# A change to a kernel

A Trainium2 kernel in Tile for eight cores. Each change is traced through the code before it is run; then its result is given, and at the end why.

## The inputs

From the reference program:

~~~python
kernel_name = 'mk_sandwich_d1_jaxref_r8_cbb9bd'
_drawn_inputs = setup_float32
def setup_float32(seed: int=0):
    np.random.seed(seed)
    _w = jnp.asarray
    def _L0_attn_setup():
        import jax, jax.numpy as jnp
        import numpy as np
        B, S, E, H = (2, 256, 512, 32)
        D = E // H
        ROPE_BASE = 10000.0
        MASK_VAL = -66504.0
        def _rope(x, cos, sin):
            x1, x2 = jnp.split(x, 2, axis=-1)
            return jnp.concatenate([x1 * cos - x2 * sin, x2 * cos + x1 * sin], axis=-1)
        key = jax.random.key(0)
        k1, k2, k3, k4, k5 = jax.random.split(key, 5)
        return {'hidden_states': jax.random.normal(k1, (B, S, E), dtype=jnp.float32), 'qkv_w': jax.random.normal(k2, (E, 3 * E), dtype=jnp.float32) * 0.02, 'qkv_b': jax.random.normal(k3, (3 * E,), dtype=jnp.float32) * 0.02, 'out_w': jax.random.normal(k4, (E, E), dtype=jnp.float32) * 0.02, 'out_b': jax.random.normal(k5, (E,), dtype=jnp.float32) * 0.02}
    _L0_attn_in = _L0_attn_setup()
    def _L0_ffn_setup():
        import jax, jax.numpy as jnp
        import numpy as np
        H = 512
        I = 256
        E = 16
        TOPK = 4
        SI = 256
        key = jax.random.key(0)
        ks = jax.random.split(key, 9)
        s = 0.02
        return {'hidden_states': jax.random.normal(ks[0], (2, 256, H), dtype=jnp.float32), 'gate_w': jax.random.normal(ks[1], (E, H), dtype=jnp.float32) * s, 'bias': jnp.zeros((E,), dtype=jnp.float32), 'Wg': jax.random.normal(ks[2], (E, I, H), dtype=jnp.float32) * s, 'Wu': jax.random.normal(ks[3], (E, I, H), dtype=jnp.float32) * s, 'Wd': jax.random.normal(ks[4], (E, H, I), dtype=jnp.float32) * s, 'Sg': jax.random.normal(ks[5], (SI, H), dtype=jnp.float32) * s, 'Su': jax.random.normal(ks[6], (SI, H), dtype=jnp.float32) * s, 'Sd': jax.random.normal(ks[7], (H, SI), dtype=jnp.float32) * s}
    _L0_ffn_in = _L0_ffn_setup()
    _d = {'L0_attn_hidden_states': _L0_attn_in['hidden_states'], 'L0_attn_qkv_w': _L0_attn_in['qkv_w'], 'L0_attn_qkv_b': _L0_attn_in['qkv_b'], 'L0_attn_out_w': _L0_attn_in['out_w'], 'L0_attn_out_b': _L0_attn_in['out_b'], 'L0_ffn_gate_w': _L0_ffn_in['gate_w'], 'L0_ffn_bias': _L0_ffn_in['bias'], 'L0_ffn_Wg': _L0_ffn_in['Wg'], 'L0_ffn_Wu': _L0_ffn_in['Wu'], 'L0_ffn_Wd': _L0_ffn_in['Wd'], 'L0_ffn_Sg': _L0_ffn_in['Sg'], 'L0_ffn_Su': _L0_ffn_in['Su'], 'L0_ffn_Sd': _L0_ffn_in['Sd']}
    _x0 = _d['L0_attn_hidden_states']
    _d['L0_attn_hidden_states'] = jax.random.normal(jax.random.fold_in(jax.random.key(0), 1), (2, 512, 512), dtype=_x0.dtype)
    del _x0
    return _d
def setup_float32(seed=0):
    import zlib
    import numpy as np
    out = dict(_drawn_inputs(seed))
    spreads = {'L0_ffn_bias': (0.0, 0.1)}
    factors = {}
    for name, (base, spread) in spreads.items():
        noise = np.random.default_rng([zlib.crc32(name.encode()), seed]).standard_normal(out[name].shape)
        drawn = base * np.exp(spread * noise) if base else spread * noise
        out[name] = jnp.asarray(drawn.astype(out[name].dtype))
    for name, factor in factors.items():
        out[name] = (out[name] * factor).astype(out[name].dtype)
    return out
def setup_inputs():
    return {k: jnp.asarray(v).astype(jnp.bfloat16) for k, v in setup_float32(0).items()}
~~~

## The kernel

This version passes the check below. Lines that stand in the diff are not repeated here, as marked.

~~~python
import numpy as np
import ml_dtypes
from concourse import mybir
import concourse.bass as bass
AF = mybir.ActivationFunctionType
ALU = mybir.AluOpType
AX = mybir.AxisListType
BF = mybir.dt.bfloat16
F32 = mybir.dt.float32
ALL = ("core_a", "core_b", "hbm")
GROUPS = [list(range(8))]
def input_shard_spec():
    return {
        "L0_ffn_Wg": (ALL, None, None),
        "L0_ffn_Wu": (ALL, None, None),
        "L0_ffn_Wd": (ALL, None, None),
    }
def _consts():
    bf = ml_dtypes.bfloat16
# ... lines 20 to 43 stand in the diff
    x = ins["L0_attn_hidden_states"]
    Wqkv, bqkv = ins["L0_attn_qkv_w"], ins["L0_attn_qkv_b"]
    Wo, bo = ins["L0_attn_out_w"], ins["L0_attn_out_b"]
    gate_w, gbias = ins["L0_ffn_gate_w"], ins["L0_ffn_bias"]
# ... lines 48 to 189 stand in the diff
                    ps = bigt()
                    for u in range(2):
                        r = r0 + 32 * u
                        T.matmul(ps[:, u, 0:n], lhsT=qS[r:r + 32, hb, 128 * i:128 * i + 128], rhs=kF[r:r + 32, hb, 0:n],
                                 start=True, stop=False)
                    for u in range(2):
# ... lines 196 to 293 stand in the diff
            y = smt((64, 512), tag="tok")
# ... lines 295 to 329 stand in the diff
                T.matmul(lg[:], lhsT=hT[:, k, :], rhs=gwT[:, k, :], start=(k == 0), stop=False)
            for k in range(4):
                T.matmul(lg[:], lhsT=lT[:, k, :], rhs=gwT[:, k, :], start=False, stop=(k == 3))
            th = dp.tile([64, 16], F32, name="th")
            A.activation(out=th[:], in_=lg[:], func=AF.Tanh, scale=0.5)
            sg = dp.tile([64, 16], F32, name="sg")
            V.tensor_scalar(out=sg[:], in0=th[:], scalar1=0.5, scalar2=0.5, op0=ALU.mult, op1=ALU.add)
            sc = dp.tile([64, 16], F32, name="sc")
            V.tensor_tensor(out=sc[:], in0=sg[:], in1=gb[:], op=ALU.add)
            m8 = dp.tile([64, 8], F32, name="m8")
            V.max(out=m8[:], in_=sc[:])
            sm4 = dp.tile([64, 1], F32, name="sm4")
            V.reduce_sum(out=sm4[:], in_=m8[:, 0:4], axis=AX.X)
            V.tensor_scalar(out=sm4[:], in0=sm4[:], scalar1=1e-20, scalar2=None, op0=ALU.add)
            ri = dp.tile([64, 1], F32, name="ri")
            V.reciprocal(out=ri[:], in_=sm4[:])
            m4 = dp.tile([64, 8], F32, name="m4")
            V.tensor_copy(out=m4[:, 0:4], in_=m8[:, 0:4])
            V.tensor_copy(out=m4[:, 4:8], in_=m8[:, 0:1].to_broadcast([64, 4]))
            rp = dp.tile([64, 16], F32, name="rp")
            V.match_replace(out=rp[:], in_to_replace=m4[:], in_values=sc[:], imm_value=1e30)
            pk = dp.tile([64, 16], F32, name="pk")
            V.tensor_scalar(out=pk[:], in0=rp[:], scalar1=1e29, scalar2=ri[:, 0:1], op0=ALU.is_ge, op1=ALU.mult)
            cw = dp.tile([64, 16], BF, name="cw")
            V.tensor_tensor(out=cw[:], in0=pk[:], in1=sc[:], op=ALU.mult)
            cp = smt((16, 64), BF, tag="tok")
# ... lines 356 to 425 stand in the diff
                cc.wait_inc(recv, inc, acquire=[fin[:]])
# ... lines 427 to 442 stand in the diff
~~~

## The check

Each version is built for the chip and then run in the instruction-level simulator with its race detector on. The run must end, and the outputs must be finite and agree with the reference within bounds. A version can fail by a data race, a semaphore race, a deadlock, NaN or inf, wrong values, a read of memory that it has not written, or a refusal by the build. The simulator fills memory that was never written with NaN and refuses most reads of bytes that still belong to an earlier tile. Tile gives a tile its slot at its first write; tiles of one tag take their slots in the order in which the code first writes them, while other ready work may be reordered; a deadlock over slots is found when the kernel is built.

## Change 1, to the kernel above

~~~diff
--- before.py
+++ after.py
@@ -20,24 +20,28 @@
     ident = np.eye(128, dtype=np.float32)
     p = np.arange(128)
     mask = np.where(p[None, :] > p[:, None], -66504.0, 0.0)
-    comb = ((p[:, None] // 32 == p[None, :] // 32) & (p[None, :] % 32 < 16)
-            & (p[:, None] % 16 == p[None, :] % 32))
     row0 = np.zeros((128, 128))
     row0[0, :] = 1.0
-    cb = np.concatenate([ident, mask, comb, row0], axis=1).astype(bf)
+    keep = (p[None, :] >= p[:, None]).astype(np.float32)
+    ind = (p[:, None] // 32 == np.arange(4)[None, :]).astype(np.float32)
+    d = p % 32
+    mats = []
+    for hb in range(2):
+        head = 4 * hb + p // 32
+        spread = ((p[:, None] == (16 * head + d)[None, :]) & (d < 16)[None, :]).astype(np.float32)
+        src = np.where(d < 8, 16 * head + d + 8, 16 * head + d - 8)
+        turn = ((p[:, None] == src[None, :]) & (d < 16)[None, :]) * np.where(d < 8, -1.0, 1.0)[None, :]
+        mats += [spread, turn]
+    cb = np.concatenate([ident, mask, row0, keep] + mats + [ind], axis=1).astype(bf)
     half = 8
     inv = (1.0 / np.float32(10000.0) ** (np.arange(half, dtype=np.float32) / np.float32(half))).astype(np.float32)
     ang = np.arange(512, dtype=np.float32)[:, None] * inv[None, :]
     cos, sin = np.cos(ang).T, np.sin(ang).T
-    tab = np.zeros((128, 513), dtype=np.float32)
-    for r in range(128):
-        c = r % 32
-        tab[r, :512] = 0.5 * (cos[c % 8] if c < 16 else sin[c % 8] * (-1.0 if c < 24 else 1.0))
-    tab[:, 512] = np.where(p % 32 == 16, -1.0, 0.0)
-    sel = np.zeros((2, 256))
-    sel[0, :128] = 1.0
-    sel[1, 128:] = 1.0
-    return cb, tab.astype(np.float32), sel.astype(bf)
+    tab = np.zeros((128, 1025), dtype=np.float32)
+    tab[:, 0:512] = 0.5 * cos[p % 8]
+    tab[:, 512:1024] = 0.5 * sin[p % 8]
+    tab[:, 1024] = np.where(p % 32 == 16, -1.0, 0.0)
+    return cb, tab.astype(np.float32)
 def kernel(tc, ins, outs):
     nc = tc.nc
     V, A, P, T = nc.vector, nc.scalar, nc.gpsimd, nc.tensor
@@ -48,142 +52,177 @@
     Wg, Wu, Wd = ins["L0_ffn_Wg"], ins["L0_ffn_Wu"], ins["L0_ffn_Wd"]
     Sg, Su, Sd = ins["L0_ffn_Sg"], ins["L0_ffn_Su"], ins["L0_ffn_Sd"]
     out = outs[0]
-    cb_np, tab_np, sel_np = _consts()
+    cb_np, tab_np = _consts()
     cb_d = nc.inline_tensor(cb_np, name="cbf")
     tab_d = nc.inline_tensor(tab_np, name="tabf")
-    sel_d = nc.inline_tensor(sel_np, name="self")
     pid_s = nc.sync.partition_id()
-    pid_a = nc.scalar.partition_id()
     b4 = nc.sync.snap((pid_s // 4) * 4)
     own = nc.sync.snap(pid_s)
-    hg_a = nc.scalar.snap((pid_a % 4) * 128)
+    hg = nc.sync.snap((pid_s % 4) * 128)
     with tc.sbuf_pool(name="w", bufs=1) as wp, tc.sbuf_pool(name="k", bufs=1) as kp, \
             tc.sbuf_pool(name="d", bufs=2) as dp, tc.psum_pool(name="big", bufs=2) as big, \
-            tc.psum_pool(name="sm", bufs=2) as sm:
+            tc.psum_pool(name="sm", bufs=1) as sm:
         def bigt():
             return big.tile([128, 2, 512], F32, name="bigt")
         def smt(shape=(128, 512), dt=F32, tag="att"):
             return sm.tile(list(shape), dt, name="ps_" + tag, tag=tag, bufs=2 if tag == "att" else 1)
-        cb = wp.tile([128, 512], BF, name="cb")
-        tab = wp.tile([128, 513], F32, name="tab")
-        sel = wp.tile([2, 256], BF, name="sel")
-        xb = wp.tile([128, 4, 512], BF, name="xb")
+        cb = wp.tile([128, 1028], BF, name="cb")
+        tab = wp.tile([128, 1025], F32, name="tab")
+        xx = wp.tile([128, 8, 512], BF, name="xx", tag="rf0")
+        xb, xn = xx[:, 0:4, :], xx[:, 4:8, :]
         wq = wp.tile([128, 4, 3, 128], BF, name="wq")
         bq = wp.tile([1, 3, 128], BF, name="bq")
+        wgu = wp.tile([128, 2, 2, 2, 512], BF, name="wgu", tag="rf1")
+        wgn, wun = wgu[:, 0], wgu[:, 1]
+        wdn = wp.tile([128, 2, 4, 256], BF, name="wdn")
+        wo = wp.tile([128, 4, 512], BF, name="wo")
+        bo_s = wp.tile([128, 512], BF, name="bo_s")
+        xo = wp.tile([64, 2, 512], BF, name="xo")
+        gw = wp.tile([16, 512], BF, name="gw")
+        gb = wp.tile([64, 16], BF, name="gb")
+        sdn = wp.tile([128, 4, 256], BF, name="sdn")
+        nc.scalar.dma_start(out=cb[:], in_=cb_d[:])
+        nc.scalar.dma_start(out=tab[:], in_=tab_d[:])
         xr = x.rearrange("b (q p) e -> p (b q) e", p=128)
         for q in range(4):
             nc.sync.dma_start(out=xb[:, q, :], in_=xr[:, bass.ds(b4 + q, 1), :])
         wr = Wqkv.rearrange("(k p) (s c) -> p k s c", p=128, s=3)
         br = bqkv.rearrange("(o s c) -> o s c", o=1, s=3)
         for s in range(3):
-            nc.scalar.dma_start(out=wq[:, :, s, :], in_=wr[:, :, s, bass.ds(hg_a, 128)])
-        nc.scalar.dma_start(out=bq[:], in_=br[:, :, bass.ds(hg_a, 128)])
-        nc.gpsimd.dma_start(out=cb[:], in_=cb_d[:])
-        nc.gpsimd.dma_start(out=tab[:], in_=tab_d[:])
-        nc.gpsimd.dma_start(out=sel[:], in_=sel_d[:])
-        ident, mask, comb, row0 = cb[:, 0:128], cb[:, 128:256], cb[:, 256:384], cb[:, 384:512]
-        ones = wp.tile([1, 128], BF, name="ones")
-        V.memset(ones[:], 1.0)
-        mh = wp.tile([128, 4], F32, name="mh")
-        V.memset(mh[:], -0.5)
-        wo = wp.tile([128, 4, 512], BF, name="wo")
+            nc.sync.dma_start(out=wq[:, :, s, :], in_=wr[:, :, s, bass.ds(hg, 128)])
+        nc.sync.dma_start(out=bq[:], in_=br[:, :, bass.ds(hg, 128)])
+        for e in range(2):
+            nc.sync.dma_start(out=wgn[:, e], in_=Wg[e].rearrange("(i p) h -> p i h", p=128))
+            nc.sync.dma_start(out=wun[:, e], in_=Wu[e].rearrange("(i p) h -> p i h", p=128))
+            nc.sync.dma_start(out=wdn[:, e], in_=Wd[e].rearrange("(k p) i -> p k i", p=128))
+        V.memset(bo_s[:], 0.0)
         nc.sync.dma_start(out=wo[:], in_=Wo.rearrange("(k p) n -> p k n", p=128))
-        bo_s = wp.tile([128, 512], BF, name="bo_s")
-        P.memset(bo_s[:], 0.0)
         nc.sync.dma_start(out=bo_s[0:1, :], in_=bo.rearrange("(o c) -> o c", o=1))
-        xo = wp.tile([64, 2, 512], BF, name="xo")
         xor = x.rearrange("b (h s j) e -> b j h s e", h=2, s=8)
         for b in range(2):
             for h in range(2):
                 nc.sync.dma_start(out=xo[32 * b:32 * b + 32, h, :], in_=xor[b, :, h, bass.ds(own, 1), :])
-        gw = wp.tile([16, 512], BF, name="gw")
         nc.sync.dma_start(out=gw[:], in_=gate_w[:, :])
-        gb = wp.tile([64, 16], BF, name="gb")
         nc.sync.dma_start(out=gb[:], in_=gbias[:].partition_broadcast(64))
-        wgn = wp.tile([128, 2, 2, 512], BF, name="wgn")
-        wun = wp.tile([128, 2, 2, 512], BF, name="wun")
-        wdn = wp.tile([128, 2, 4, 256], BF, name="wdn")
-        sgn = wp.tile([128, 2, 512], BF, name="sgn")
-        sun = wp.tile([128, 2, 512], BF, name="sun")
-        sdn = wp.tile([128, 4, 256], BF, name="sdn")
-        nc.sync.dma_start(out=wgn[:], in_=Wg.rearrange("e (i p) h -> p e i h", p=128))
-        nc.sync.dma_start(out=wun[:], in_=Wu.rearrange("e (i p) h -> p e i h", p=128))
-        nc.sync.dma_start(out=wdn[:], in_=Wd.rearrange("e (k p) i -> p e k i", p=128))
-        nc.sync.dma_start(out=sgn[:], in_=Sg.rearrange("(i p) h -> p i h", p=128))
-        nc.sync.dma_start(out=sun[:], in_=Su.rearrange("(i p) h -> p i h", p=128))
         nc.sync.dma_start(out=sdn[:], in_=Sd.rearrange("(k p) i -> p k i", p=128))
-        def ln_stats(src_list, n, name):
-            p = src_list[0].shape[0]
-            st = kp.tile([p, n, 6], F32, name=name + "_st")
-            mv = kp.tile([p, n, 2], F32, name=name + "_mv")
-            ve = kp.tile([p, n], F32, name=name + "_ve")
-            rs = kp.tile([p, n], F32, name=name + "_rs")
-            for i, s in enumerate(src_list):
-                V.bn_stats(out=st[:, i, :], in_=s)
-                V.bn_aggr(out=mv[:, i, :], in_=st[:, i, :])
-            V.tensor_scalar(out=ve[:], in0=mv[:, :, 1], scalar1=1e-5, scalar2=None, op0=ALU.add)
-            P.tensor_tensor(out=rs[:], in0=ve[:], in1=mh[:p, :n], op=ALU.pow)
+        ident, mask, row0, keep = (cb[:, 128 * i:128 * i + 128] for i in range(4))
+        spread = (cb[:, 512:640], cb[:, 768:896])
+        turn = (cb[:, 640:768], cb[:, 896:1024])
+        ind = cb[:, 1024:1028]
+        ones = wp.tile([1, 128], BF, name="ones")
+        V.memset(ones[:], 1.0)
+        mh = wp.tile([128, 1], F32, name="mh")
+        V.memset(mh[:], -0.5)
+        warm = wp.tile([128, 512], BF, name="warm", tag="cwb0")
+        V.memset(warm[:], 0.0)
+        wps = smt(tag="tok")
+        for _ in range(12):
+            T.matmul(wps[:], lhsT=warm[:, 0:128], rhs=warm[:], start=True, stop=True)
+        def ln_stats(src, name):
+            p = src.shape[0]
+            st = kp.tile([p, 6], F32, name=name + "_st")
+            mv = kp.tile([p, 2], F32, name=name + "_mv")
+            rs = kp.tile([p, 1], F32, name=name + "_rs")
+            ve = kp.tile([p, 1], F32, name=name + "_ve")
+            V.bn_stats(out=st[:], in_=src)
+            V.bn_aggr(out=mv[:], in_=st[:])
+            V.tensor_scalar(out=ve[:], in0=mv[:, 1:2], scalar1=1e-5, scalar2=None, op0=ALU.add)
+            P.tensor_tensor(out=rs[:], in0=ve[:], in1=mh[:p, :], op=ALU.pow)
             return mv, rs
-        xn = wp.tile([128, 4, 512], BF, name="xn")
-        xnT = wp.tile([128, 4, 512], BF, name="xnT")
-        for qq in range(2):
-            mv, rs = ln_stats([xb[:, 2 * qq + i, :] for i in range(2)], 2, f"ln1_{qq}")
-            for i in range(2):
-                q = 2 * qq + i
-                V.tensor_scalar(out=xn[:, q, :], in0=xb[:, q, :], scalar1=mv[:, i, 0:1], scalar2=rs[:, i:i + 1],
-                                op0=ALU.subtract, op1=ALU.mult)
-                tp = smt((128, 4, 128), BF)
-                for e in range(4):
-                    T.transpose(tp[:, e, :], xn[:, q, 128 * e:128 * e + 128], ident)
-                A.copy(out=xnT[:, :, 128 * q:128 * q + 128], in_=tp[:])
-        w2 = wp.tile([128, 4, 2, 8, 32], BF, name="w2")
-        b2 = wp.tile([1, 2, 8, 32], BF, name="b2")
+        xnT = wp.tile([128, 4, 512], BF, name="xnT", tag="r2")
+        stats = [ln_stats(xb[:, q, :], f"ln1_{q}") for q in range(4)]
+        for q in range(4):
+            mv, rs = stats[q]
+            V.tensor_scalar(out=xn[:, q, :], in0=xb[:, q, :], scalar1=mv[:, 0:1], scalar2=rs[:, 0:1],
+                            op0=ALU.subtract, op1=ALU.mult)
+            tp = smt((128, 4, 128), BF)
+            for e in range(4):
+                T.transpose(tp[:, e, :], xn[:, q, 128 * e:128 * e + 128], ident)
+            A.copy(out=xnT[:, :, 128 * q:128 * q + 128], in_=tp[:])
+        bc = wp.tile([128, 2], F32, name="bc")
+        bps = smt((128, 130), tag="tok")
         for s in range(2):
-            for (w_, d_) in ((wq[:, :, s, :].rearrange("p k (h c) -> p k h c", c=16), w2[:, :, s]),
-                             (bq[:, s:s + 1, :].rearrange("p k (h c) -> p k h c", c=16), b2[:, s:s + 1])):
-                eng = V
-                eng.tensor_copy(out=d_[:, :, :, 0:16], in_=w_)
-                eng.tensor_copy(out=d_[:, :, :, 24:32], in_=w_[:, :, :, 0:8])
-                eng.tensor_copy(out=d_[:, :, :, 16:24], in_=w_[:, :, :, 8:16])
-        bc = wp.tile([128, 4], F32, name="bc")
-        bps = smt((128, 132))
-        for s in range(2):
-            for hb in range(2):
-                T.matmul(bps[:, 2 * s + hb:2 * s + hb + 1], lhsT=b2[:, s, 4 * hb:4 * hb + 4, :].rearrange("p h c -> p (h c)"),
-                         rhs=ones[:, 0:1], start=True, stop=True)
-        T.matmul(bps[:, 4:132], lhsT=ones[:], rhs=bq[:, 2, :], start=True, stop=True)
-        V.tensor_copy(out=bc[:], in_=bps[:, 0:4])
+            T.matmul(bps[:, s:s + 1], lhsT=bq[:, s, :], rhs=ones[:, 0:1], start=True, stop=True)
+        T.matmul(bps[:, 2:130], lhsT=ones[:], rhs=bq[:, 2, :], start=True, stop=True)
+        V.tensor_copy(out=bc[:], in_=bps[:, 0:2])
         bvb = wp.tile([128, 128], F32, name="bvb")
-        V.tensor_copy(out=bvb[:], in_=bps[:, 4:132])
+        V.tensor_copy(out=bvb[:], in_=bps[:, 2:130])
         qS = wp.tile([128, 2, 512], BF, name="qS")
-        qF = wp.tile([128, 2, 512], BF, name="qF")
         kF = wp.tile([128, 2, 512], BF, name="kF")
         vE = wp.tile([128, 4, 8, 17], BF, name="vE")
         V.memset(vE[:], 1.0)
-        for hb in range(2):
-            for s in range(2):
-                ps = bigt()
-                for k in range(4):
-                    T.matmul(ps[:, 0, :], lhsT=w2[:, k, s, 4 * hb:4 * hb + 4, :].rearrange("p h c -> p (h c)"),
-                             rhs=xnT[:, k, :], start=(k == 0), stop=(k == 3))
-                pr = dp.tile([128, 512], BF, name="pr")
-                V.scalar_tensor_tensor(out=pr[:], in0=ps[:, 0, :], scalar=bc[:, 2 * s + hb:2 * s + hb + 1], in1=tab[:, 0:512],
+        ab = wp.tile([128, 2, 2], F32, name="ab")
+        for s in (1, 0):
+            ps = smt()
+            for k in range(4):
+                T.matmul(ps[:], lhsT=wq[:, k, s, :], rhs=xnT[:, k, :], start=(k == 0), stop=(k == 3))
+            pc = dp.tile([128, 2, 512], BF, name="pc", tag="pc")
+            for c in range(2):
+                V.scalar_tensor_tensor(out=pc[:, c, :], in0=ps[:], scalar=bc[:, s:s + 1], in1=tab[:, 512 * c:512 * c + 512],
                                        op0=ALU.add, op1=ALU.mult)
-                T.matmul(ps[:, 1, :], lhsT=comb, rhs=pr[:], start=True, stop=True)
+            rp = bigt()
+            for hb in range(2):
+                T.matmul(rp[:, hb, :], lhsT=spread[hb], rhs=pc[:, 0, :], start=True, stop=False)
+                T.matmul(rp[:, hb, :], lhsT=turn[hb], rhs=pc[:, 1, :], start=False, stop=True)
                 if s == 0:
-                    A.copy(out=qS[:, hb, :], in_=ps[:, 1, :])
+                    A.copy(out=qS[:, hb, :], in_=rp[:, hb, :])
                 else:
-                    A.activation(out=kF[:, hb, :], in_=ps[:, 1, :], func=AF.Identity, bias=tab[:, 512:513], scale=1.0)
+                    A.activation(out=kF[:, hb, :], in_=rp[:, hb, :], func=AF.Identity, bias=tab[:, 1024:1025], scale=1.0)
         for t in range(4):
             ps = smt()
             for k in range(4):
                 T.matmul(ps[:, 0:128], lhsT=xnT[:, k, 128 * t:128 * t + 128], rhs=wq[:, k, 2, :], start=(k == 0), stop=(k == 3))
             V.tensor_tensor(out=vE[:, t, :, 0:16], in0=ps[:, 0:128].rearrange("p (h c) -> p h c", c=16),
                             in1=bvb[:].rearrange("p (h c) -> p h c", c=16), op=ALU.add)
-        mx = wp.tile([128, 4, 256], BF, name="mx")
-        P.memset(mx[:], 0.0)
         def attention(hf):
-            for i in (2 * hf, 2 * hf + 1):
+            cx = dp.tile([128, 2, 8, 16], BF, name=f"cx{hf}", bufs=1)
+            for pr in range(4):
+                hb, r0 = pr // 2, 64 * (pr % 2)
+                q1 = 256 * hf + 256
+                tiles = [[(2 * hf, 0, 256 * hf), (2 * hf + 1, 256, 256 * hf + 128)]]
+                if hf:
+                    tiles.insert(0, [(0, 0, 256), (1, 256, 256)])
+                pts = {}
+                for ti, blocks in enumerate(tiles):
+                    w = blocks[-1][1] + q1 - blocks[-1][2]
+                    ps = bigt()
+                    for j, c, q0 in blocks:
+                        for u in range(2):
+                            r = r0 + 32 * u
+                            T.matmul(ps[:, u, c:c + q1 - q0], lhsT=kF[r:r + 32, hb, 128 * j:128 * j + 128],
+                                     rhs=qS[r:r + 32, hb, q0:q1], start=True, stop=True)
+                    diag = blocks[0][0] == 2 * hf
+                    pt = dp.tile([128, 2, 512], BF, name="ptd" if diag else "pto")
+                    A.activation(out=pt[:, :, 0:w], in_=ps[:, :, 0:w], func=AF.Exp)
+                    for j, c, q0 in blocks:
+                        pts[j] = (pt, c, q0)
+                    if diag:
+                        for u in range(2):
+                            dg = pt[:, u, :].rearrange("p (a c) -> p a c", c=256)[:, :, 0:128]
+                            V.scalar_tensor_tensor(out=dg, in0=dg, scalar=3e38,
+                                                   in1=keep.unsqueeze(1).to_broadcast([128, 2, 128]), op0=ALU.min, op1=ALU.mult)
+                pv = smt((128, 2, 2, 17))
+                for u in range(2):
+                    for i in range(2):
+                        nj = 2 * hf + i + 1
+                        for j in range(nj):
+                            pt, c, q0 = pts[j]
+                            c += 256 * hf + 128 * i - q0
+                            T.matmul(pv[:, i, u, :], lhsT=pt[:, u, c:c + 128], rhs=vE[:, j, 2 * pr + u, :],
+                                     start=(j == 0), stop=(j == nj - 1))
+                rc = dp.tile([128, 2, 2], F32, name="rc")
+                V.reciprocal(out=rc[:], in_=pv[:, :, :, 16])
+                V.tensor_tensor(out=cx[:, :, 2 * pr:2 * pr + 2, :], in0=pv[:, :, :, 0:16],
+                                in1=rc[:].unsqueeze(3).to_broadcast([128, 2, 2, 16]), op=ALU.mult)
+            cps = smt((128, 2, 128), BF)
+            for i in range(2):
+                T.transpose(cps[:, i, :], cx[:, i, :, :].rearrange("p h c -> p (h c)"), ident)
+            V.tensor_copy(out=cT[hf][:], in_=cps[:].rearrange("p i (s c) -> p (i s) c", c=32))
+        cT = [wp.tile([128, 8, 32], BF, name=f"cT{h}") for h in range(2)]
+        def subtract_max():
+            mx = wp.tile([128, 4, 256], BF, name="mx", tag="wq")
+            V.memset(mx[:], 0.0)
+            for i in range(4):
                 n = 128 * (i + 1)
                 for pr in range(4):
                     hb, r0 = pr // 2, 64 * (pr % 2)
@@ -196,98 +235,66 @@
                         T.matmul(ps[:, u, 128 * i:n], lhsT=ident, rhs=mask, start=False, stop=True)
                     c0 = 64 * pr + 16
                     V.tensor_reduce(out=mx[:, i, c0:c0 + 33:32], in_=ps[:, :, 0:n], axis=AX.X, op=ALU.max)
-            pm = smt((128, 2, 256))
+            pm = bigt()
             for hb in range(2):
-                for i in range(2):
-                    T.matmul(pm[:, hb, 128 * i:128 * i + 128], lhsT=mx[:, 2 * hf + i, 128 * hb:128 * hb + 128], rhs=ident,
+                for i in range(4):
+                    T.matmul(pm[:, hb, 128 * i:128 * i + 128], lhsT=mx[:, i, 128 * hb:128 * hb + 128], rhs=ident,
                              start=True, stop=True)
-            qs = slice(256 * hf, 256 * hf + 256)
-            V.tensor_tensor(out=qF[:, :, qs], in0=pm[:], in1=qS[:, :, qs], op=ALU.add)
-            pv = smt((128, 2, 8, 17))
-            for pr in range(4):
-                hb, r0 = pr // 2, 64 * (pr % 2)
-                grp = []
-                for g in range(hf + 1):
-                    diag = g == hf
-                    w = 384 if diag else 512
-                    ps = bigt()
-                    for u in range(2):
-                        r = r0 + 32 * u
-                        for jj in range(2):
-                            j = 2 * g + jj
-                            q0 = 256 * hf + (128 if diag and jj else 0)
-                            q1 = 256 * hf + 256
-                            T.matmul(ps[:, u, 256 * jj:256 * jj + q1 - q0], lhsT=kF[r:r + 32, hb, 128 * j:128 * j + 128],
-                                     rhs=qF[r:r + 32, hb, q0:q1], start=True, stop=True)
-                    pt = dp.tile([128, 2, 512], BF, name=f"pt{g}", bufs=3)
-                    A.activation(out=pt[:, :, 0:w], in_=ps[:, :, 0:w], func=AF.Exp)
-                    if diag:
-                        for u in range(2):
-                            dg = pt[:, u, :].rearrange("p (a c) -> p a c", c=256)[:, :, 0:128]
-                            P.affine_select(out=dg, in_=dg, pattern=[[0, 2], [1, 128]], compare_op=ALU.is_ge, fill=0.0,
-                                            base=0, channel_multiplier=-1)
-                    grp.append(pt)
-                for u in range(2):
-                    h = 2 * pr + u
-                    for i in range(2):
-                        nj = 2 * hf + i + 1
-                        for j in range(nj):
-                            g, jj = j // 2, j % 2
-                            c = 256 * jj + 128 * i
-                            if g == hf and jj == 1:
-                                c = 256
-                            T.matmul(pv[:, i, h, :], lhsT=grp[g][:, u, c:c + 128], rhs=vE[:, j, h, :],
-                                     start=(j == 0), stop=(j == nj - 1))
-            rc = dp.tile([128, 2, 8], F32, name="rc")
-            V.reciprocal(out=rc[:], in_=pv[:, :, :, 16])
-            cx = dp.tile([128, 2, 8, 16], BF, name="cx")
-            V.tensor_tensor(out=cx[:], in0=pv[:, :, :, 0:16], in1=rc[:].unsqueeze(3).to_broadcast([128, 2, 8, 16]), op=ALU.mult)
-            cps = smt((128, 2, 128), BF)
-            for i in range(2):
-                T.transpose(cps[:, i, :], cx[:, i, :, :].rearrange("p h c -> p (h c)"), ident)
-            cT = dp.tile([128, 8, 32], BF, name="cT")
-            V.tensor_copy(out=cT[:], in_=cps[:].rearrange("p i (s c) -> p (i s) c", c=32))
+            V.tensor_tensor(out=qS[:], in0=pm[:], in1=qS[:], op=ALU.add)
+        def send(hf):
             cr = wp.tile([128, 8, 32], BF, name=f"cr{hf}")
             with tc.collective(replica_groups=GROUPS, shared_outs=[cr[:]], sems=1, stream=f"c{hf}") as cc:
                 (recv,) = cc.sems
-                inc = cc.remote_dma_broadcast_einops(cr[:], cT[:], remote_sem=recv, rearrange="R p S c -> S p R c")
+                inc = cc.remote_dma_broadcast_einops(cr[:], cT[hf][:], remote_sem=recv, rearrange="R p S c -> S p R c")
                 cc.wait_inc(recv, inc, acquire=[cr[:]])
-            return cr
+            return cr, cc.triggers[-1]
         gwT = wp.tile([128, 4, 16], BF, name="gwT")
-        wgT = wp.tile([128, 2, 2, 4, 128], BF, name="wgT")
-        wuT = wp.tile([128, 2, 2, 4, 128], BF, name="wuT")
-        wdT = wp.tile([128, 2, 2, 512], BF, name="wdT")
         sgT = wp.tile([128, 2, 4, 128], BF, name="sgT")
         suT = wp.tile([128, 2, 4, 128], BF, name="suT")
         sdT = wp.tile([128, 2, 512], BF, name="sdT")
-        def prep_gate():
-            tp = smt((128, 4, 16), BF, tag="prep")
-            for k in range(4):
-                T.transpose(tp[:, k, :], gw[:, 128 * k:128 * k + 128], ident[0:16, 0:16])
-            V.tensor_copy(out=gwT[:], in_=tp[:])
         cnt = [0]
         def tr4(dst, srcs):
-            tp = smt((128, 4, 128), BF, tag="prep")
+            tp = smt((128, 4, 128), BF, tag="att")
             for k in range(4):
                 T.transpose(tp[:, k, :], srcs[k], ident)
             eng = V.tensor_copy if cnt[0] % 2 else A.copy
             cnt[0] += 1
             eng(out=dst, in_=tp[:])
-        def prep_shared():
+        def prep_gate():
+            tp = smt((128, 4, 16), BF, tag="att")
+            for k in range(4):
+                T.transpose(tp[:, k, :], gw[:, 128 * k:128 * k + 128], ident[0:16, 0:16])
+            V.tensor_copy(out=gwT[:], in_=tp[:])
+        def prep_rest():
+            sgu = wp.tile([128, 2, 2, 512], BF, name="sgu", tag="r2")
+            sgn, sun = sgu[:, 0], sgu[:, 1]
+            nc.sync.dma_start(out=sgn, in_=Sg.rearrange("(i p) h -> p i h", p=128))
+            nc.sync.dma_start(out=sun, in_=Su.rearrange("(i p) h -> p i h", p=128))
             for (n, t_) in ((sgn, sgT), (sun, suT)):
                 for ib in range(2):
                     tr4(t_[:, ib, :, :], [n[:, ib, 128 * k:128 * k + 128] for k in range(4)])
             for ib in range(2):
                 tr4(sdT[:, ib, :].rearrange("p (k c) -> p k c", c=128), [sdn[:, k, 128 * ib:128 * ib + 128] for k in range(4)])
-        def prep_experts():
-            for e in range(2):
-                for (n, t_) in ((wgn, wgT), (wun, wuT)):
-                    for ib in range(2):
-                        tr4(t_[:, e, ib, :, :], [n[:, e, ib, 128 * k:128 * k + 128] for k in range(4)])
-            for e in range(2):
-                for ib in range(2):
-                    tr4(wdT[:, e, ib, :].rearrange("p (k c) -> p k c", c=128),
-                        [wdn[:, e, k, 128 * ib:128 * ib + 128] for k in range(4)])
+        WA = {}
+        units = [(e, nm, ib) for e in range(2) for nm in "gud" for ib in range(2)]
+        mine = {}
+        def prep_unit(n):
+            e, nm, ib = units[n]
+            m = wp.tile([128, 512], BF, name=f"m{nm}{e}{ib}")
+            src = {"g": wgn, "u": wun, "d": wdn}[nm]
+            if nm == "d":
+                srcs = [src[:, e, k, 128 * ib:128 * ib + 128] for k in range(4)]
+            else:
+                srcs = [src[:, e, ib, 128 * k:128 * k + 128] for k in range(4)]
+            tr4(m[:].rearrange("p (k c) -> p k c", c=128), srcs)
+            mine[units[n]] = m
+        def gather_unit(n):
+            every = wp.tile([128, 8, 512], BF, name="all%d%s%d" % units[n])
+            with tc.collective(replica_groups=GROUPS, shared_outs=[every[:]], sems=1, stream=f"w{n % 4}") as cc:
+                (recv,) = cc.sems
+                inc = cc.remote_dma_broadcast_einops(every[:], mine[units[n]][:], remote_sem=recv, repeat="R p c -> S p R c")
+                cc.wait_inc(recv, inc, acquire=[every[:]])
+            WA[units[n]] = every
         def tokens(hf, cr):
             cg = dp.tile([128, 4, 2, 32], BF, name="cg")
             V.tensor_copy(out=cg[:].rearrange("p k b c -> p b k c"), in_=cr[:].rearrange("p (b k) c -> p b k c", b=2))
@@ -295,35 +302,30 @@
             T.matmul(y[:], lhsT=row0[:, 0:64], rhs=bo_s[:], start=True, stop=False)
             for k in range(4):
                 T.matmul(y[:], lhsT=cg[:, k, :, :].rearrange("p b c -> p (b c)"), rhs=wo[:, k, :], start=False, stop=(k == 3))
-            mv, rs = ln_stats([y[:]], 1, f"lna{hf}")
-            xs = kp.tile([64, 512], F32, name=f"xs_{hf}")
+            mv, rs = ln_stats(y[:], f"lna{hf}")
+            xs = kp.tile([64, 512], F32, name="xs", bufs=2)
             V.scalar_tensor_tensor(out=xs[:], in0=y[:], scalar=rs[:, 0:1], in1=xo[:, hf, :], op0=ALU.mult, op1=ALU.add)
-            mv2, rs2 = ln_stats([xs[:]], 1, f"lnb{hf}")
-            hh = dp.tile([64, 512], BF, name="hh")
-            V.tensor_scalar(out=hh[:], in0=xs[:], scalar1=mv2[:, 0, 0:1], scalar2=rs2[:, 0:1], op0=ALU.subtract, op1=ALU.mult)
+            mv2, rs2 = ln_stats(xs[:], f"lnb{hf}")
+            hh = dp.tile([64, 512], BF, name="hh", tag="hh")
+            V.tensor_scalar(out=hh[:], in0=xs[:], scalar1=mv2[:, 0:1], scalar2=rs2[:, 0:1], op0=ALU.subtract, op1=ALU.mult)
             hp = smt((128, 4, 64), BF, tag="tok")
             for k in range(4):
                 T.transpose(hp[:, k, :], hh[:, 128 * k:128 * k + 128], ident[0:64, 0:64])
             hT = kp.tile([128, 4, 64], BF, name=f"hT{hf}")
             V.tensor_copy(out=hT[:], in_=hp[:])
-            hA = wp.tile([128, 8, 4, 64], BF, name=f"hA{hf}")
-            with tc.collective(replica_groups=GROUPS, shared_outs=[hA[:]], sems=1, stream=f"h{hf}") as cc:
-                (recv,) = cc.sems
-                inc = cc.remote_dma_broadcast_einops(hA[:], hT[:], remote_sem=recv, repeat="R p k c -> S p R k c")
-                cc.wait_inc(recv, inc, acquire=[hA[:]])
             nb = dp.tile([64, 2], F32, name="nb")
-            V.scalar_tensor_tensor(out=nb[:, 0:1], in0=mv2[:, 0, 0:1], scalar=-1.0, in1=rs2[:], op0=ALU.mult, op1=ALU.mult)
-            V.scalar_tensor_tensor(out=nb[:, 1:2], in0=mv[:, 0, 0:1], scalar=-1.0, in1=rs[:], op0=ALU.mult, op1=ALU.mult)
-            h2 = dp.tile([64, 512], F32, name="h2")
+            V.scalar_tensor_tensor(out=nb[:, 0:1], in0=mv2[:, 0:1], scalar=-1.0, in1=rs2[:], op0=ALU.mult, op1=ALU.mult)
+            V.scalar_tensor_tensor(out=nb[:, 1:2], in0=mv[:, 0:1], scalar=-1.0, in1=rs[:], op0=ALU.mult, op1=ALU.mult)
+            h2 = dp.tile([64, 512], F32, name="h2", tag="pc")
             A.activation(out=h2[:], in_=xs[:], func=AF.Identity, scale=rs2[:, 0:1], bias=nb[:, 0:1])
-            hl = dp.tile([64, 512], BF, name="hl")
+            hl = dp.tile([64, 512], BF, name="hl", bufs=1)
             P.tensor_tensor(out=hl[:], in0=h2[:], in1=hh[:], op=ALU.subtract)
             x1 = kp.tile([64, 512], F32, name=f"x1_{hf}")
             A.activation(out=x1[:], in_=xs[:], func=AF.Identity, bias=nb[:, 1:2], scale=1.0)
             lp = smt((128, 4, 64), BF, tag="tok")
             for k in range(4):
                 T.transpose(lp[:, k, :], hl[:, 128 * k:128 * k + 128], ident[0:64, 0:64])
-            lT = dp.tile([128, 4, 64], BF, name="lT")
+            lT = dp.tile([128, 4, 64], BF, name="lT", bufs=1)
             A.copy(out=lT[:], in_=lp[:])
             lg = smt((64, 16), tag="tok")
             for k in range(4):
@@ -356,70 +358,64 @@
             T.transpose(cp[:], cw[:], ident[0:64, 0:64])
             cwT = dp.tile([16, 64], BF, name="cwT")
             V.tensor_copy(out=cwT[:], in_=cp[:])
-            cwR = wp.tile([2, 8, 64], BF, name=f"cwR{hf}")
-            with tc.collective(replica_groups=GROUPS, shared_outs=[cwR[:]], sems=1, stream=f"g{hf}") as cc:
-                (recv,) = cc.sems
-                inc = cc.remote_dma_broadcast_einops(cwR[:], cwT[:], remote_sem=recv, rearrange="R (S a) c -> S a R c")
-                cc.wait_inc(recv, inc, acquire=[cwR[:]])
-            return x1, hT, hA, cwR
-        def shared(hf, hT):
+            cwb = wp.tile([128, 8, 2, 64], BF, name=f"cwb{hf}", tag=f"cwb{hf}")
+            for q in range(2):
+                ps = smt((128, 8, 64), tag="tok")
+                for e in range(8):
+                    ex = 8 * q + e
+                    T.matmul(ps[:, e, :], lhsT=cb[0:16, ex:ex + 1].to_broadcast([16, 128]), rhs=cwT[:], start=True, stop=True)
+                (A.copy if q else V.tensor_copy)(out=cwb[:, 4 * q:4 * q + 4].rearrange("p r a c -> p (r a) c"), in_=ps[:])
+            return x1, hT, cwb
+        def moe(hf, hT, cwb):
+            ps = bigt()
+            for gu, wT in ((0, sgT), (1, suT)):
+                for ib in range(2):
+                    for k in range(4):
+                        T.matmul(ps[:, gu, 64 * ib:64 * ib + 64], lhsT=wT[:, ib, k, :], rhs=hT[:, k, :],
+                                 start=(k == 0), stop=(k == 3))
+            sls = dp.tile([128, 128], F32, name="sls", bufs=1)
+            A.activation(out=sls[:], in_=ps[:, 0, 0:128], func=AF.Silu)
             zs = kp.tile([128, 2, 64], BF, name=f"zs{hf}")
-            ps = smt((128, 2, 2, 64), tag="prep")
+            V.tensor_tensor(out=zs[:].rearrange("p i c -> p (i c)"), in0=ps[:, 1, 0:128], in1=sls[:], op=ALU.mult)
+            f = smt(tag="f")
             for ib in range(2):
-                for gu, wT in ((0, sgT), (1, suT)):
-                    for k in range(4):
-                        T.matmul(ps[:, gu, ib, :], lhsT=wT[:, ib, k, :], rhs=hT[:, k, :], start=(k == 0), stop=(k == 3))
-            sl = dp.tile([128, 2, 64], F32, name="sl")
-            A.activation(out=sl[:], in_=ps[:, 0, :, :], func=AF.Silu)
-            V.tensor_tensor(out=zs[:], in0=ps[:, 1, :, :], in1=sl[:], op=ALU.mult)
-            return zs
-        def moe(hf, hA, cwR):
-            cwb = kp.tile([128, 2, 512], BF, name=f"cwb{hf}")
-            for e in range(2):
-                ps = smt()
-                T.matmul(ps[:], lhsT=sel[:, 128 * e:128 * e + 128], rhs=cwR[:].rearrange("p r c -> p (r c)"), start=True, stop=True)
-                A.copy(out=cwb[:, e, :], in_=ps[:])
-            z = kp.tile([128, 2, 2, 512], BF, name=f"z{hf}")
-            for e in range(2):
-                for ib in range(2):
+                T.matmul(f[0:64, :], lhsT=zs[:, ib, :], rhs=sdT[:, ib, :], start=(ib == 0), stop=False)
+            for a in range(2):
+                for g in range(2):
                     ps = bigt()
-                    for gu, wT in ((0, wgT), (1, wuT)):
-                        for k in range(4):
-                            T.matmul(ps[:, gu, :], lhsT=wT[:, e, ib, k, :], rhs=hA[:, :, k, :], start=(k == 0), stop=(k == 3))
+                    for gu in range(2):
+                        for e in range(4):
+                            for ib in range(2):
+                                w_ = WA[a, "gu"[gu], ib]
+                                c = 128 * e + 64 * ib
+                                for k in range(4):
+                                    T.matmul(ps[:, gu, c:c + 64], lhsT=w_[:, 4 * g + e, 128 * k:128 * k + 128], rhs=hT[:, k, :],
+                                             start=(k == 0), stop=(k == 3))
                     sl = dp.tile([128, 512], BF, name="slb")
                     A.activation(out=sl[:], in_=ps[:, 0, :], func=AF.Silu)
                     t = dp.tile([128, 512], BF, name="tb")
                     V.tensor_tensor(out=t[:], in0=ps[:, 1, :], in1=sl[:], op=ALU.mult)
-                    V.tensor_tensor(out=z[:, e, ib, :].rearrange("p (t r c) -> p r t c", t=4, r=8),
-                                    in0=t[:].rearrange("p (r t c) -> p r t c", r=8, t=4),
-                                    in1=cwb[:, e, :].rearrange("p (r t c) -> p r t c", r=8, t=4), op=ALU.mult)
-            po = kp.tile([128, 4, 512], BF, name=f"po{hf}")
-            for t in range(4):
-                ps = smt()
-                first = True
-                for e in range(2):
-                    for ib in range(2):
-                        T.matmul(ps[:], lhsT=z[:, e, ib, 128 * t:128 * t + 128], rhs=wdT[:, e, ib, :], start=first, stop=(e == 1 and ib == 1))
-                        first = False
-                (A.copy if t % 2 else V.tensor_copy)(out=po[:, t, :], in_=ps[:])
-            pa = wp.tile([64, 8, 512], BF, name=f"pa{hf}")
-            with tc.collective(replica_groups=GROUPS, shared_outs=[pa[:]], sems=1, stream=f"p{hf}") as cc:
-                (recv,) = cc.sems
-                inc = cc.remote_dma_broadcast_einops(pa[:], po[:], remote_sem=recv, rearrange="R (S p) t c -> S (t p) R c")
-                cc.wait_inc(recv, inc, acquire=[pa[:]])
-            return pa
-        def final(hf, pa, zs, x1):
-            f = smt((64, 512), tag="tok")
-            for ib in range(2):
-                T.matmul(f[:], lhsT=zs[:, ib, :], rhs=sdT[:, ib, :], start=(ib == 0), stop=False)
-            for r in range(8):
-                T.matmul(f[:], lhsT=ident[0:64, 0:64], rhs=pa[:, r, :], start=False, stop=(r == 7))
-            mv, rs = ln_stats([f[:]], 1, f"lnc{hf}")
-            t = dp.tile([64, 512], F32, name="tt")
-            V.tensor_scalar(out=t[:], in0=f[:], scalar1=mv[:, 0, 0:1], scalar2=rs[:, 0:1], op0=ALU.subtract, op1=ALU.mult)
-            x2 = dp.tile([64, 512], BF, name="x2")
-            V.tensor_tensor(out=x2[:], in0=t[:], in1=x1[:], op=ALU.add)
-            fin = wp.tile([64, 8, 512], BF, name=f"fin{hf}")
+                    z = dp.tile([128, 4, 2, 64], BF, name="z")
+                    V.tensor_tensor(out=z[:], in0=t[:].rearrange("p (e i c) -> p e i c", e=4, i=2),
+                                    in1=cwb[:, 4 * g:4 * g + 4, a, :].unsqueeze(2).to_broadcast([128, 4, 2, 64]), op=ALU.mult)
+                    for ep in range(2):
+                        for ib in range(2):
+                            for o_ in range(2):
+                                e = 2 * ep + o_
+                                T.matmul(f[64 * o_:64 * o_ + 64, :], lhsT=z[:, e, ib, :], rhs=WA[a, "d", ib][:, 4 * g + e, :],
+                                         start=(o_ == 1 and a == 0 and g == 0 and ep == 0 and ib == 0),
+                                         stop=(a == 1 and g == 1 and ep == 1 and ib == 1))
+            return f
+        def final(hf, f, x1):
+            fo = dp.tile([64, 512], F32, name="fo", tag="pc")
+            A.copy(out=fo[:], in_=f[64:128, :])
+            fs = dp.tile([64, 512], F32, name="fs", tag="pc")
+            V.tensor_tensor(out=fs[:], in0=f[0:64, :], in1=fo[:], op=ALU.add)
+            mv, rs = ln_stats(fs[:], f"lnc{hf}")
+            V.tensor_scalar(out=fs[:], in0=fs[:], scalar1=mv[:, 0:1], scalar2=rs[:, 0:1], op0=ALU.subtract, op1=ALU.mult)
+            x2 = dp.tile([64, 512], BF, name="x2", tag="hh")
+            V.tensor_tensor(out=x2[:], in0=fs[:], in1=x1[:], op=ALU.add)
+            fin = wp.tile([64, 8, 512], BF, name=f"fin{hf}", tag=f"rf{hf}")
             with tc.collective(replica_groups=GROUPS, shared_outs=[fin[:]], sems=1, stream=f"f{hf}") as cc:
                 (recv,) = cc.sems
                 inc = cc.remote_dma_broadcast_einops(fin[:], x2[:], remote_sem=recv, repeat="R p c -> S p R c")
@@ -427,16 +423,42 @@
             o = out.rearrange("b (h r j) e -> b h j r e", h=2, r=8)
             for b in range(2):
                 (nc.sync if b else nc.scalar).dma_start(out=o[b, hf], in_=fin[32 * b:32 * b + 32, :, :])
+        for n in range(8):
+            prep_unit(n)
+            gather_unit(n)
+        attention(0)
+        for s, t_ in ((1, kF), (0, qS)):
+            for hb in range(2):
+                V.tensor_reduce(out=ab[:, s, hb:hb + 1], in_=t_[:, hb, :], axis=AX.X, op=ALU.max, apply_absolute_value=True)
+        pb = wp.tile([128, 2], BF, name="pb")
+        V.tensor_tensor(out=pb[:], in0=ab[:, 0, :], in1=ab[:, 1, :], op=ALU.mult)
+        bnd = smt((1, 8), tag="tok")
+        for hb in range(2):
+            T.matmul(bnd[:, 4 * hb:4 * hb + 4], lhsT=pb[:, hb:hb + 1], rhs=ind, start=True, stop=True)
+        okh = wp.tile([1, 8], F32, name="okh")
+        V.tensor_scalar(out=okh[:], in0=bnd[:], scalar1=60.0, scalar2=None, op0=ALU.is_le)
+        oki = wp.tile([1, 1], mybir.dt.int32, name="oki")
+        V.tensor_reduce(out=oki[:], in_=okh[:], axis=AX.X, op=ALU.min)
+        ok = nc.values_load(oki[:, 0:1], min_val=0, max_val=1)
+        with tc.If(ok == 0):
+            subtract_max()
+            attention(0)
+        cr0, trig0 = send(0)
         prep_gate()
-        cr0 = attention(0)
         t0 = tokens(0, cr0)
-        cr1 = attention(1)
-        prep_experts()
-        prep_shared()
+        attention(1)
+        for n in range(8, 12):
+            prep_unit(n)
+        with tc.issue_after(trig0.ins):
+            for n in range(8, 10):
+                gather_unit(n)
+        prep_rest()
+        cr1, trig1 = send(1)
+        with tc.issue_after(trig1.ins):
+            for n in range(10, 12):
+                gather_unit(n)
         t1 = tokens(1, cr1)
-        zs0 = shared(0, t0[1])
-        pa0 = moe(0, t0[2], t0[3])
-        zs1 = shared(1, t1[1])
-        pa1 = moe(1, t1[2], t1[3])
-        final(0, pa0, zs0, t0[0])
-        final(1, pa1, zs1, t1[0])
+        f0 = moe(0, t0[1], t0[2])
+        final(0, f0, t0[0])
+        f1 = moe(1, t1[1], t1[2])
+        final(1, f1, t1[0])
~~~

### Trace

1. The diff in order.
   - `_consts`: `comb` and `sel` go. `keep`, two `spread`/`turn` pairs and `ind` come, so `cb` is 1028 wide and `tab` 1025.
   - Setup: loads move to the sync and scalar queues. `xx` (tag rf0) holds `xb` and `xn`, and `wgu` (rf1) holds `wgn` and `wun`. `warm` takes tag cwb0, and `sm` has bufs=1 except for "att".
   - Projection: `w2`/`b2` are replaced by rotation matmuls into `rp`.
   - `attention` drops the max. `subtract_max` (`mx`, tag wq) runs under `tc.If`.
   - `send` is split out. Expert weights are gathered by `gather_unit` on streams w0 to w3, and the hA, cwR and pa collectives go.
   - `tokens` builds `cwb` locally. `moe` runs all 16 experts on the core's own 64 tokens and accumulates in `f`. `final` adds the two halves of `f`.

2. Constants. Do the slices match the concatenation? ident, mask, row0 and keep sit at 0, 128, 256, 384. Spread0, turn0, spread1, turn1 follow at 512, 640, 768, 896, and ind at 1024:1028. The kernel takes `spread = (cb[:, 512:640], cb[:, 768:896])`, `turn = (cb[:, 640:768], cb[:, 896:1024])` and `ind = cb[:, 1024:1028]`, which agree.
   Rotation for hb=1, p=37: head 5, d=5. Spread picks row 85 with cos[85%8=5]. Turn picks row 93 with sign -1 and sin[93%8=5], giving x1·cos − x2·sin. For d=12, turn picks d=4 with +1 and sin[4]. The rotation is right. Rows with d≥16 are zero, and row 16 of `kF` gets −1 from `tab[:, 1024:1025]`.

3. PSUM space. `big` has 2 slots of 4096 B, or 4 banks. "att" has 2, "tok" 1 and "f" 1, for a total of 8 of 8. The widest "tok" tile, (128, 8, 64) fp32, is 2048 B: one bank.

4. SBUF space in bytes, each slot rounded to 32.
   - `w`, fixed part: cb 2080, tab 4128, rf0 8192, wq 3072, bq 768, rf1 8192, wdn 4096, wo 4096, bo_s 1024, xo 2048, gw 1024, gb 32, sdn 2048, ones 256, mh 32, cwb0 2048, r2 4096, bc 32, bvb 512, qS and kF 4096, vE 1088, ab 32, cT 1024, cr 1024, gwT 128, sgT/suT/sdT 6144. These come to 61312.
   - `w`, rest: twelve `m` at 1024 (12288), twelve `all` at 8192 (98304), cwb1 2048, pb/okh/oki 96. `w` is 174048.
   - `k`: ten statistics sets at 128 (1280), xs 4096, hT 1024, x1 4096, zs 512, which is 11008.
   - `d`: pc 4096, cx 1024, ptd 4096, pto 4096, rc 64, cg 1024, hh 2048, nb 64, hl 1024, lT 512, router tiles 896 + 64, cwT 256, sls 512, slb, tb and z 6144, which is 25920.
   The total is 210976. The Trainium skill's SBUF page gives about 208 KiB usable, leaving about 1,850 B. It fits narrowly.

5. Score tiles without the maximum. For hf=1 the off-diagonal blocks are (0,0,256) and (1,256,256), w=512. The diagonal blocks are (2,0,256) and (3,256,384), w=384. Is an unwritten column read? For i=1, j=3, c = 256+256+128−384 = 256, so columns 256:384 are read, and all were written by Exp. For j=1, i=1, c = 384 of 512, also written. `keep` has c≥p (query ≥ key) and covers columns 0:128 and 256:384, the two diagonal blocks.
   Could Exp overflow? `ok` requires the per-head bound Σ max|q|·max|k| ≤ 60. If it fails, `subtract_max` and `attention(0)` rerun before `send(0)`, and the earlier `cT[0]` is overwritten. The drawn inputs give q and k of order 1, so the bound is far below 60. Values in the first pass are clamped on the diagonal by min 3e38.

6. `subtract_max` row mapping. Column 64·pr+16+32·u of `mx`, transposed per hb, lands on row r0+32u+16, the row multiplied by `kF`'s −1. Its tag "wq" is free once the V projection has read `wq`, which precedes it. No collective sits inside the `If`, so a core taking it strands no peer.

7. Accumulation flags in `f`. Could the second start clear the first half's sums? `f[0:64]` starts with the `zs` matmul, ib=0. `f[64:128]` starts at o_=1, a=g=ep=ib=0, after an o_=0 matmul without start. The Trainium skill's PSUM page says a start clears the bank only on the quadrants written, here 2 and 3, so quadrants 0 and 1 keep their bits. The last trip (a=g=ep=ib=1) stops both halves. All these matmuls use 128 rows, so no two row tiles meet in the bank. In `pv` and `moe`'s `ps` each group finishes before the next start in its bank.

8. Expert indexing. `cb[0:16, ex:ex+1]` broadcast selects row ex of `cwT`. With ex=8q+e and destination (r a), r=4q+e//2 and a=e%2, so the expert is 2r+a, matching the shard of two per core. Gathered `WA[a, nm, ib][:, R]` is core R's local expert a. In the trip g=1, e=3, slot 7 meets `cwb[:, 7, a]`. `t` columns 128e+64ib agree with "(e i c)". The down weights are [i, 512 h], the right orientation for `rhs`. Every token meets all 16 experts, so the dropped pa sum is not needed.

9. Tag reuse and slot deadlock.
   - "tok": wps, bps, bnd, y, hp, lp, lg, cp, two `ps`. Each is last read before the next is needed: y's last reader is `xs`, ahead of hp.
   - "pc": pc, pc, h2, h2, fo, fs, fo, fs over 2 slots. fo0 and fs0 need h2 of both halves read, and `hl` does that in `tokens`.
   - "rf1": `wgu`'s last readers are units 8 and 9 (1,u), ahead of fin1. "rf0": `xn` is read by the first transposes.
   - "r2": `sgu` waits for `xnT`'s V matmuls. "hh": x2 follows both halves.
   No later first write feeds an earlier release.

10. Collectives. Could w0, used by n=0, 4 and 8, mix increments? Each `tc.collective` requests its own `sems=1` and waits `recv` for its own `inc`. The library's allocation is not printed, so no fault follows from these lines. `issue_after(trig0.ins)` only delays units 8 and 9 behind `send(0)`, with ready signals exempt, and every core runs the same order. Destinations `all…` have slots of their own, so no remote write meets an older tile there.

11. Operand legality. GpSimd touches only SBUF (`pow`, `hl`). In `final`, `A.copy` moves `f[64:128]` to partitions 0:63, so V's add has one PSUM input and one SBUF input. Scores for u=0 and u=1 use different row tiles but go to different banks.

12. Weighing. No printed line gives a certain fault. The residual risks are the SBUF margin of about 1,850 B and the reuse of streams w0 to w3. The riskiest new access is the pair of half-bank accumulations in `f`, closed by the `start=(o_ == 1 and a == 0 …)` flag acting only on quadrants 2 and 3. The version is forecast to pass.

Verdict before the run: it passes the check (chance of passing: 75 in 100).

### Result

The version passed the check.

## Why change 1 passed

A near version read memory that it had not written, or went out of bounds:

~~~text
concourse.bass_interp.WorkerFailure: Worker process crashed during simulation: 1 (exit code 1), 2 (exit code 1), 3 (exit code 1), 4 (exit code 1), 5 (exit code 1), 6 (exit code 1), 7 (exit code 1)
Worker 1 raised RuntimeError: Attempt to read data for sbuf tensor gwT_299 (id: 49) accessed memory that's uninitialized
(The other workers' errors are in this exception's `raised`, and on stderr.)
~~~

From that version to this one:

~~~diff
--- before.py
+++ after.py
@@ -261,4 +261,9 @@
             cnt[0] += 1
             eng(out=dst, in_=tp[:])
+        def prep_gate():
+            tp = smt((128, 4, 16), BF, tag="att")
+            for k in range(4):
+                T.transpose(tp[:, k, :], gw[:, 128 * k:128 * k + 128], ident[0:16, 0:16])
+            V.tensor_copy(out=gwT[:], in_=tp[:])
         def prep_rest():
             sgu = wp.tile([128, 2, 2, 512], BF, name="sgu", tag="r2")
@@ -266,8 +271,4 @@
             nc.sync.dma_start(out=sgn, in_=Sg.rearrange("(i p) h -> p i h", p=128))
             nc.sync.dma_start(out=sun, in_=Su.rearrange("(i p) h -> p i h", p=128))
-            tp = smt((128, 4, 16), BF, tag="att")
-            for k in range(4):
-                T.transpose(tp[:, k, :], gw[:, 128 * k:128 * k + 128], ident[0:16, 0:16])
-            V.tensor_copy(out=gwT[:], in_=tp[:])
             for (n, t_) in ((sgn, sgT), (sun, suT)):
                 for ib in range(2):
@@ -444,4 +445,5 @@
             attention(0)
         cr0, trig0 = send(0)
+        prep_gate()
         t0 = tokens(0, cr0)
         attention(1)
~~~

The order that could most easily have broken is the first write of `gwT` against its first read. `tokens(0, cr0)` reads it in `T.matmul(lg[:], lhsT=hT[:, k, :], rhs=gwT[:, k, :], start=(k == 0), stop=False)`.

Tile takes dependencies from the order in which the code writes them, so a read traced before any write has nothing to wait for. In the passing version `prep_gate()` stands between `cr0, trig0 = send(0)` and `t0 = tokens(0, cr0)`. Its `V.tensor_copy(out=gwT[:], in_=tp[:])` fills all 4 × 16 columns on 128 partitions from `gw`, loaded at setup.

In the near version the same transposes and copy stood inside `prep_rest`, which is called only after `tokens(0, cr0)` and `attention(1)`. The message names exactly that tile: "sbuf tensor gwT_299 … accessed memory that's uninitialized". The reader is therefore likely the `lg` matmul of half 0. The rule comes from the check's text (unwritten memory is refused) and from the code's order.

The other weights in `prep_rest`, `sgT`, `suT` and `sdT`, are first read in `moe`, which is called after it, so they could stay there.

On a chip. No chip run of this version is shown, and a pass in the simulator leaves that open.

The trace in hindsight. The forecast was right, but no step tested the place where the near version failed: who writes `gwT` before `tokens(0, cr0)`. Step 4 only counts its 128 bytes. Step 12 names the halves of `f` as the riskiest access instead.

Step 4, "ten statistics sets at 128 (1280)": the names are ln1_0 to ln1_3 plus lna, lnb and lnc for two halves, 4 + 6 = 10, and four tiles of 32 bytes make 128, so this holds. Step 9, "fo0 and fs0 need h2 of both halves read", holds: both `tokens` calls precede `final`.

Step 10 left the semaphore allocation as a doubt; the run showed no race on the reused streams. The pass also settles the narrow space sum, as far as the build goes.

To carry over. When a change moves preparation code into a helper called later, check for each tile it fills that the call stands before the first reader in the code's order, here `prep_gate()` before `tokens(0, cr0)`.
